# A change to a kernel

A Trainium2 kernel in Tile for eight cores. Each change is traced through the code before it is run; then its result is given, and at the end why.

## The inputs

From the reference program:

~~~python
kernel_name = 'mk_prb_d1_jaxref_r4_4ffff2'
~~~

The reference program's inputs, by name, type and shape, before any split over the cores:

~~~text
L0_attn_x: bfloat16 [16, 512, 256]
L0_attn_log_lambda: bfloat16 [64]
L0_attn_B_w: bfloat16 [64, 256]
L0_attn_C_w: bfloat16 [256, 64]
L0_attn_D_skip: bfloat16 [256]
L0_attn_ssm_norm_w: bfloat16 [256]
L0_attn_ffn_norm_w: bfloat16 [256]
L0_attn_w1: bfloat16 [688, 256]
L0_attn_w2: bfloat16 [256, 688]
L0_attn_w3: bfloat16 [688, 256]
L0_ffn_gate_w: bfloat16 [32, 256]
L0_ffn_gate_bias: bfloat16 [32]
L0_ffn_w_gate: bfloat16 [32, 128, 256]
L0_ffn_w_up: bfloat16 [32, 128, 256]
L0_ffn_w_down: bfloat16 [32, 256, 128]
L0_ffn_sh_gate: bfloat16 [256, 256]
L0_ffn_sh_up: bfloat16 [256, 256]
L0_ffn_sh_down: bfloat16 [256, 256]
~~~

## The kernel

This version passes the check below.

~~~python
import contextlib
import concourse.bass as bass
from concourse import mybir
from concourse.masks import make_identity
BF = mybir.dt.bfloat16
F32 = mybir.dt.float32
ALU = mybir.AluOpType
ACT = mybir.ActivationFunctionType
AX = mybir.AxisListType
P = 128
D = 256
NE = 32
FF = 688
NJ = 8
BLOCKS = [(0, 4), (4, 3), (7, 1)]
CORES = ("core_a", "core_b", "hbm")
LAG = [2, 2, 2]
GROUP = [list(range(8))]
def input_shard_spec():
    return {"L0_attn_x": (CORES, None, None)}
def kernel(tc, ins, outs):
    nc = tc.nc
    v, s, g, pe, sp = nc.vector, nc.scalar, nc.gpsimd, nc.tensor, nc.sync
    i = {k.replace("L0_", ""): a[tuple([slice(None)] * len(a.shape))] for k, a in ins.items()}
    out = outs[0][:, :, :].flatten_outer_dims()
    x = i["attn_x"].flatten_outer_dims()
    with contextlib.ExitStack() as st:
        const = st.enter_context(tc.sbuf_pool(name="const", bufs=1))
        wp = st.enter_context(tc.sbuf_pool(name="weights", bufs=1))
        act = st.enter_context(tc.sbuf_pool(name="act", bufs=1))
        tmp = st.enter_context(tc.sbuf_pool(name="tmp", bufs=3))
        work = st.enter_context(tc.sbuf_pool(name="work", bufs=4))
        apool = st.enter_context(tc.sbuf_pool(name="apool", bufs=16))
        cbp = st.enter_context(tc.sbuf_pool(name="cbp", bufs=8))
        dram = st.enter_context(tc.tile_pool(name="dram", bufs=1, space=bass.MemoryType.DRAM))
        pacc = st.enter_context(tc.psum_pool(name="pacc", bufs=1))
        pgu = st.enter_context(tc.psum_pool(name="pgu", bufs=4))
        psm = st.enter_context(tc.psum_pool(name="psm", bufs=2))
        swap = [0]
        def sm_tile(shape, dt, name):
            if swap[0]:
                swap[0] += 1
                return pacc.tile(shape, dt, name=name, tag=f"acc{swap[0] % 2}")
            return psm.tile(shape, dt, name=name, tag="sm")
        x_sb = act.tile([P, NJ, D], BF, name="x_sb")
        xv = x.rearrange("(j p) d -> p j d", p=P)
        order_pool = contextlib.ExitStack()
        order_pool.enter_context(tc.manual_schedule(engines={mybir.EngineType.Pool, mybir.EngineType.SP}))
        sp.dma_start(out=x_sb[:, 0, :], in_=xv[:, 0, :])
        s.dma_start(out=x_sb[:, 1, :], in_=xv[:, 1, :])
        g.dma_start(out=x_sb[:, 2:4, :], in_=xv[:, 2:4, :])
        shg = wp.tile([P, 2, 256], BF, name="shg")
        shu = wp.tile([P, 2, 256], BF, name="shu")
        shd = wp.tile([P, 2, 256], BF, name="shd")
        gT = wp.tile([P, 2, NE], BF, name="gT")
        xT = act.tile([P, 2, 1024], BF, name="xT")
        BwT = wp.tile([P, 2, 64], BF, name="BwT")
        gw = wp.tile([NE, D], BF, name="gw")
        g.dma_start(out=gw[:], in_=i["ffn_gate_w"])
        sp.dma_start_transpose(out=shg[:], in_=i["ffn_sh_gate"])
        sp.dma_start_transpose(out=shu[:], in_=i["ffn_sh_up"])
        ones = const.tile([P, 512], BF, name="ones")
        v.memset(ones[:], 1.0)
        ident = const.tile([P, P], BF, name="ident")
        make_identity(nc, ident[:])
        mhalf = const.tile([P, 4], F32, name="mhalf")
        v.memset(mhalf[:], -0.5)
        warm = const.tile([P, 1], F32, name="warm")
        s.activation(out=warm[:], in_=ones[:, 0:1], func=ACT.Silu)
        lam = const.tile([64, 1], BF, name="lam")
        bias = const.tile([P, NE], BF, name="bias")
        g.dma_start(out=bias[:], in_=i["ffn_gate_bias"].rearrange("(o e) -> o e", o=1).to_broadcast([P, NE]))
        ssw = const.tile([P, 2], BF, name="ssw")
        ffw = const.tile([P, 2], BF, name="ffw")
        dsk = const.tile([P, D], BF, name="dsk")
        ssb = const.tile([P, D], BF, name="ssb")
        ffb = const.tile([P, D], BF, name="ffb")
        Cw = wp.tile([P, 2, P], BF, name="Cw")
        w2r = wp.tile([P, 2, P], BF, name="w2r")
        bus = [act.tile([P, 4, P], BF, name=f"bus{h}") for h in range(2)]
        combs = [act.tile([P, 4, P], BF, name=f"comb{h}") for h in range(2)]
        a_tail = act.tile([P, 1, 512], BF, name="a_tail")
        w1T = wp.tile([P, 2, FF], BF, name="w1T")
        w3T = wp.tile([P, 2, FF], BF, name="w3T")
        w13 = wp.tile([P, 2, 112], BF, name="w13")
        w2T = wp.tile([P, 6, D], BF, name="w2T")
        wgv = i["ffn_w_gate"].rearrange("e i h -> (e i) h")
        wuv = i["ffn_w_up"].rearrange("e i h -> (e i) h")
        wdv = i["ffn_w_down"].rearrange("e h i -> (e h) i")
        GS = [4, 4, 8, 8, 8]
        wg, wu, wd, where, est = [], [], [], [], []
        for k, gs in enumerate(GS):
            wg.append(wp.tile([P, 2, gs * P], BF, name=f"wg{k}"))
            wu.append(wp.tile([P, 2, gs * P], BF, name=f"wu{k}"))
            wd.append(wp.tile([P, 1, gs * D], BF, name=f"wd{k}"))
            est.append(len(where))
            where += [(k, r) for r in range(gs)]
        def load_wd(k):
            e0, e1 = est[k], est[k] + GS[k]
            sp.dma_start_transpose(out=wd[k][:], in_=wdv[e0 * D:e1 * D, :])
        def load_w(k, down=True):
            e0, e1 = est[k], est[k] + GS[k]
            sp.dma_start_transpose(out=wg[k][:], in_=wgv[e0 * P:e1 * P, :])
            sp.dma_start_transpose(out=wu[k][:], in_=wuv[e0 * P:e1 * P, :])
            if k == 0:
                sp.dma_start_transpose(out=shd[:], in_=i["ffn_sh_down"])
            if down:
                load_wd(k)
        for k in range(3):
            load_w(k, down=(k < 2))
        sp.dma_start_transpose(out=BwT[:], in_=i["attn_B_w"])
        def late_weights():
            load_wd(2)
            load_w(3)
            sp.dma_start_transpose(out=xT[:, :, 512:1024], in_=x[512:1024, :])
            load_w(4)
        def ffn_weights():
            sp.dma_start_transpose(out=w1T[:], in_=i["attn_w1"])
            sp.dma_start_transpose(out=w3T[:], in_=i["attn_w3"])
        def ffn_down_weights():
            sp.dma_start_transpose(out=w2T[:, 0:5, :], in_=i["attn_w2"][:, 0:640])
        wps = pgu.tile([P, 512], F32, name="wps", tag="gu")
        def warm_up(n, w=512, after=None):
            with contextlib.ExitStack() as es:
                if after is not None:
                    es.enter_context(tc.issue_after(after.ins))
                for k in range(n):
                    ii = pe.matmul(wps[:, 0:w], lhsT=ones[:, 0:P], rhs=ones[:, 0:w], start=True, stop=True)
            return ii
        mv = const.tile([P, NJ, 2], F32, name="mv")
        rstd = const.tile([P, NJ], F32, name="rstd")
        ve = const.tile([P, NJ], F32, name="ve")
        xn = act.tile([P, NJ, D], BF, name="xn")
        xnT = act.tile([P, 2, 1024], BF, name="xnT")
        def ln_stats(j0, n, mid=None):
            bss = []
            for j in range(j0, j0 + n):
                bss.append(tmp.tile([P, 6], F32, name="bs"))
                v.bn_stats(out=bss[-1][:], in_=x_sb[:, j, :])
            for k, j in enumerate(range(j0, j0 + n)):
                v.bn_aggr(out=mv[:, j, :], in_=bss[k][:])
            js = slice(j0, j0 + n)
            if mid:
                mid()
            v.tensor_scalar_add(ve[:, js], mv[:, js, 1], 1e-5)
            g.tensor_tensor(out=rstd[:, js], in0=ve[:, js], in1=mhalf[:, 0:n], op=ALU.pow)
        def ln_apply(j0, n):
            for j in range(j0, j0 + n):
                v.tensor_scalar(out=xn[:, j, :], in0=x_sb[:, j, :], scalar1=mv[:, j, 0:1], scalar2=rstd[:, j:j + 1],
                                op0=ALU.subtract, op1=ALU.mult)
        def ln(j0, n):
            ln_stats(j0, n)
            ln_apply(j0, n)
        def transposed(dst, src, j0, n, scale=None, evac=None):
            pt = sm_tile([P, 2, n, P], BF, name="pt")
            for k in range(n):
                for c in range(2):
                    ii = pe.transpose(pt[:, c, k, :], src[:, j0 + k, c * P:(c + 1) * P], ident[:])
            for c in range(2):
                d = dst[:, c, j0 * P:(j0 + n) * P]
                sv = pt[:, c, :, :].rearrange("p a b -> p (a b)")
                if scale is not None:
                    s.activation(out=d, in_=sv, func=ACT.Copy, scale=scale[:, c:c + 1])
                else:
                    (evac[c] if evac else s.copy)(out=d, in_=sv)
            return ii
        wsum = const.tile([P, NE], F32, name="wsum")
        bias5 = const.tile([P, NE], F32, name="bias5")
        cd = [dram.tile([NE, 512], BF, name=f"cd{h}") for h in range(2)]
        BIG = 1e30
        sh3 = [P, 4, NE]
        def b3(a, n):
            return a.unsqueeze(2).to_broadcast([P, 4, n])
        def e3(a):
            return a.unsqueeze(1).to_broadcast(sh3)
        def route_steps(h):
            js = slice(4 * h, 4 * h + 4)
            R = {}
            def t(name, shape, dt=F32):
                R[name] = act.tile(shape, dt, name=f"{name}{h}", tag=f"r_{name}")
                return R[name]
            def sm():
                mw = t("mw", sh3)
                g.tensor_tensor(out=mw[:], in0=e3(wsum[:]), in1=b3(mv[:, js, 0], NE), op=ALU.mult)
            R["pre"] = sm
            def s0():
                lg = sm_tile(sh3, F32, name="lg")
                for k in range(4):
                    j = 4 * h + k
                    for c in range(2):
                        R["mm"] = pe.matmul(lg[:, k, :], lhsT=xT[:, c, j * P:(j + 1) * P], rhs=gT[:, c, :], start=(c == 0), stop=(c == 1))
                R["lg"] = lg
            def s1():
                lg = R["lg"]
                mw = R["mw"]
                v.tensor_tensor(out=mw[:], in0=lg[:], in1=mw[:], op=ALU.subtract)
                v.tensor_tensor(out=mw[:], in0=mw[:], in1=b3(rstd[:, js], NE), op=ALU.mult)
                th = t("th", sh3)
                s.activation(out=th[:], in_=mw[:], func=ACT.Tanh, scale=0.5)
                scores = t("scores", sh3)
                g.tensor_scalar(out=scores[:], in0=th[:], scalar1=0.5, scalar2=0.5, op0=ALU.mult, op1=ALU.add)
                sc = t("sc", sh3)
                v.scalar_tensor_tensor(out=sc[:], in0=th[:], scalar=0.5, in1=e3(bias5[:]), op0=ALU.mult, op1=ALU.add)
            def s2():
                scp = R["sc"][:].rearrange("p j (g a b) -> p (j g) a b", a=2, b=2)
                hi = t("hi", [P, 32, 2])
                pr = t("pr", [P, 32, 2])
                v.tensor_tensor(out=hi[:], in0=scp[:, :, :, 0], in1=scp[:, :, :, 1], op=ALU.max)
                v.tensor_tensor(out=pr[:], in0=scp[:, :, :, 0], in1=scp[:, :, :, 1], op=ALU.add)
                gs = t("gs", [P, 32])
                g2 = t("g2", [P, 32])
                v.tensor_tensor(out=gs[:], in0=hi[:, :, 0], in1=hi[:, :, 1], op=ALU.add)
                v.tensor_tensor(out=g2[:], in0=pr[:, :, 0], in1=pr[:, :, 1], op=ALU.max)
                v.tensor_tensor(out=gs[:], in0=gs[:], in1=g2[:], op=ALU.max)
                gm = t("gm", [P, 32])
                gtop = t("gtop", [P, 4, 8])
                with contextlib.ExitStack() as es:
                    if h == 0:
                        es.enter_context(tc.issue_after(last["dve"].ins))
                    for k in range(4):
                        v.max(out=gtop[:, k, :], in_=gs[:, k * 8:(k + 1) * 8])
                v.memset(gtop[:, :, 4:8], -BIG)
                for k in range(4):
                    v.match_replace(out=gm[:, k * 8:(k + 1) * 8], in_to_replace=gtop[:, k, :], in_values=gs[:, k * 8:(k + 1) * 8],
                                    imm_value=BIG)
            def s3():
                msk = t("msk", sh3)
                v.scalar_tensor_tensor(out=msk[:].rearrange("p j (g a) -> p (j g) a", a=4),
                                       in0=R["gm"][:].unsqueeze(2).to_broadcast([P, 32, 4]), scalar=BIG,
                                       in1=R["sc"][:].rearrange("p j (g a) -> p (j g) a", a=4), op0=ALU.is_equal, op1=ALU.mult)
                top = t("top", [P, 4, 8])
                mr = t("mr", sh3)
                for k in range(4):
                    v.max(out=top[:, k, :], in_=msk[:, k, :])
                for k in range(4):
                    v.match_replace(out=mr[:, k, :], in_to_replace=top[:, k, :], in_values=msk[:, k, :], imm_value=BIG)
            def s4():
                cw = t("cw", [P, 4, NE + 1])
                v.memset(cw[:, :, NE], 1e-20)
                v.scalar_tensor_tensor(out=cw[:, :, 0:NE], in0=R["mr"][:], scalar=BIG, in1=R["scores"][:], op0=ALU.is_equal, op1=ALU.mult)
                den = t("den", [P, 4])
                v.reduce_sum(out=den[:], in_=cw[:], axis=AX.X)
                v.reciprocal(den[:], den[:])
                comb = combs[h]
                R["comb"] = v.scalar_tensor_tensor(out=comb[:, :, 0:NE], in0=cw[:, :, 0:NE], scalar=2.5, in1=b3(den[:], NE), op0=ALU.mult, op1=ALU.mult)
            def s4b():
                comb = combs[h]
                cps = pgu.tile([P, 512], BF, name="cps", tag="gu") if h == 0 else sm_tile([P, 512], BF, name="cps")
                for k in range(4):
                    pe.transpose(cps[:, k * P:(k + 1) * P], comb[:, k, :], ident[:])
                cT = t("cT", [NE, 512], BF)
                s.copy(out=cT[:], in_=cps[0:NE, :])
                if h == 0:
                    for e4 in range(2):
                        tt = cbp.tile([P, 4, 512], BF, name="cb", tag="cb")
                        cbs[0, e4] = tt[:]
                        for k in range(4):
                            src = cT[e4 * 4 + k:e4 * 4 + k + 1, :]
                            g.dma_start(out=tt[:, k, :], in_=src.unsqueeze(1).to_broadcast([1, P, 512]))
                        if e4 == 0:
                            g.dma_start(out=cd[h][:], in_=cT[:])
                    g.memset(wd[2][:, 0, 0:2], 0.0)
                    late_weights()
                else:
                    g.dma_start(out=cd[h][:], in_=cT[:])
            return [s0, s1, s2, s3, s4, s4b, R]
        def load_cb(b, e4, eng):
            j0, nj = BLOCKS[b]
            T = nj * P
            t = cbp.tile([P, 2048], BF, name="cb", tag="cb")
            tv = t[:, 0:4 * T].rearrange("p (e t) -> p e t", e=4)
            h, jj = divmod(j0, 4)
            src = cd[h][e4 * 4:(e4 + 1) * 4, jj * P:jj * P + T]
            ins_ = eng.dma_start(out=tv, in_=src.unsqueeze(0).to_broadcast([P, 4, T]))
            return tv, ins_
        CwT = wp.tile([P, D], BF, name="CwT")
        dsw = const.tile([P, D], BF, name="dsw")
        lamf = const.tile([P, 1], F32, name="lamf")
        ffwf = const.tile([P, 2], F32, name="ffwf")
        v2 = const.tile([P, NJ], F32, name="v2")
        r2 = const.tile([P, NJ], F32, name="r2")
        ms = const.tile([P, NJ], F32, name="ms")
        r3 = const.tile([P, NJ], F32, name="r3")
        x2 = act.tile([P, NJ, D], F32, name="x2")
        xd = act.tile([P, 4, D], F32, name="xd")
        z = act.tile([P, NJ, D], BF, name="z")
        zT = act.tile([P, 2, 1024], BF, name="zT")
        hsT = {}
        def dsw_step():
            g.memset(lamf[64:P], 0.0)
            for h in range(2):
                g.memset(bus[h][:, :, 64:P], 0.0)
            g.tensor_tensor(out=dsw[:], in0=dsk[:], in1=ssb[:], op=ALU.mult)
        def ssm_setup():
            s.activation(out=lamf[0:64], in_=lam[:], func=ACT.Tanh, scale=0.5)
            v.tensor_scalar(out=lamf[0:64], in0=lamf[0:64], scalar1=0.5, scalar2=0.5, op0=ALU.mult, op1=ALU.add)
            for c in range(2):
                v.tensor_scalar_mul(BwT[:, c, :], BwT[:, c, :], ssw[:, c:c + 1])
            v.tensor_copy(ffwf[:], ffw[:])
            ctp = sm_tile([P, D], BF, name="ctp")
            for c in range(2):
                pe.transpose(ctp[:, c * P:(c + 1) * P], Cw[:, c, :], ident[:])
            s.copy(out=CwT[:], in_=ctp[:])
        def w2_tail():
            g.memset(w13[:, :, 48:64], 0.0)
            g.memset(w2T[:, 5, :], 0.0)
            g.memset(a_tail[:], 0.0)
            g.memset(combs[1][:, :, NE:P], 0.0)
            w2p = sm_tile([P, D], BF, name="w2p")
            for c in range(2):
                pe.transpose(w2p[:, c * P:(c + 1) * P], w2r[:, c, :], ident[:])
            s.copy(out=w2T[64:112, 5, :], in_=w2p[0:48, :])
        def w13_step():
            s.copy(out=w13[:, :, 0:48], in_=w1T[:, :, 640:FF])
            s.copy(out=w13[:, :, 64:112], in_=w3T[:, :, 640:FF])
        def r2_step(h):
            js = slice(4 * h, 4 * h + 4)
            g.tensor_tensor(out=v2[:, js], in0=rstd[:, js], in1=rstd[:, js], op=ALU.mult)
            g.tensor_tensor(out=v2[:, js], in0=v2[:, js], in1=mv[:, js, 1], op=ALU.mult)
            g.tensor_scalar(out=v2[:, js], in0=v2[:, js], scalar1=1e-6, scalar2=None, op0=ALU.add)
            g.tensor_tensor(out=r2[:, js], in0=v2[:, js], in1=mhalf[:], op=ALU.pow)
        def xd_step(h, ks=range(4)):
            for k in ks:
                j = 4 * h + k
                g.tensor_tensor(out=xd[:, j % 4, :], in0=xn[:, j, :], in1=dsw[:], op=ALU.mult)
                g.tensor_scalar(out=xd[:, j % 4, :], in0=xd[:, j % 4, :], scalar1=r2[:, j:j + 1], scalar2=None, op0=ALU.mult)
                g.tensor_tensor(out=xd[:, j % 4, :], in0=xd[:, j % 4, :], in1=xn[:, j, :], op=ALU.add)
        def scan_step(h):
            js = slice(4 * h, 4 * h + 4)
            bu = sm_tile([P, 4, 64], F32, name="bu")
            for k in range(4):
                j = 4 * h + k
                for c in range(2):
                    pe.matmul(bu[:, k, :], lhsT=xnT[:, c, j * P:(j + 1) * P], rhs=BwT[:, c, :], start=(c == 0), stop=(c == 1))
            v.tensor_tensor(out=bus[h][:, :, 0:64], in0=bu[:], in1=r2[:, js].unsqueeze(2).to_broadcast([P, 4, 64]), op=ALU.mult)
            bt = sm_tile([P, 512], BF, name="bt")
            for k in range(4):
                pe.transpose(bt[:, k * P:(k + 1) * P], bus[h][:, k, :], ident[:])
            hsT[h] = act.tile([P, 512], BF, name=f"hsT{h}")
            bts[h] = bt
            scan_piece(h, 0)
        bts = {}
        def scan_piece(h, k):
            sl = slice(k * P, (k + 1) * P)
            init = 0.0 if k == 0 else hsT[h][:, k * P - 1:k * P]
            v.tensor_tensor_scan(out=hsT[h][:, sl], data0=lamf[:].to_broadcast([P, P]), data1=bts[h][:, sl], initial=init,
                                 op0=ALU.mult, op1=ALU.add)
        def x2_step(j):
            h, k = divmod(j, 4)
            yp = sm_tile([P, D], F32, name="yp")
            pe.matmul(yp[:], lhsT=hsT[h][:, k * P:(k + 1) * P], rhs=CwT[:], start=True, stop=True)
            v.tensor_tensor(out=x2[:, j, :], in0=xd[:, j % 4, :], in1=yp[:], op=ALU.add)
            sq = tmp.tile([P, D], F32, name="sq")
            s.activation(out=sq[:], in_=x2[:, j, :], func=ACT.Square, accum_out=ms[:, j:j + 1])
        def r3_step(h):
            js = slice(4 * h, 4 * h + 4)
            g.tensor_scalar(out=ms[:, js], in0=ms[:, js], scalar1=1.0 / D, scalar2=1e-6, op0=ALU.mult, op1=ALU.add)
            g.tensor_tensor(out=r3[:, js], in0=ms[:, js], in1=mhalf[:], op=ALU.pow)
        def z_step(h, ks):
            for k in ks:
                j = 4 * h + k
                s.activation(out=z[:, j, :], in_=x2[:, j, :], func=ACT.Copy, scale=r3[:, j:j + 1])
        def dma_transposed(dst, src, j0, n):
            for j in range(j0, j0 + n):
                sp.dma_start_transpose(out=dst[:, :, j * P:(j + 1) * P], in_=src[:, j, :])
        def zf_step(ks):
            for j in ks:
                z_step(j // 4, [j % 4])
                g.tensor_tensor(out=z[:, j, :], in0=z[:, j, :], in1=ffb[:], op=ALU.mult)
                dma_transposed(zT, z, j, 1)
        def ready_step():
            jk = const.tile([1, 24], BF, name="jk")
            for k, src in enumerate((zT, xnT)):
                n = 8 if src is zT else 4
                sv = src[0:1, :, 1024 - n * P:1024].rearrange("p c (j t) -> p c j t", t=P)[:, :, :, 0]
                ii = g.tensor_copy(jk[:, 16 * k:16 * k + 2 * n].rearrange("p (c j) -> p c j", c=2), sv)
            last_pool.append(ii)
        def base_step(h):
            for k in range(4):
                j = 4 * h + k
                g.tensor_tensor(out=x2[:, j, :], in0=x2[:, j, :], in1=x_sb[:, j, :], op=ALU.add)
        units = []
        for k in range(2):
            units.append(dict(wg=lambda c, k=k: shg[:, c, k * P:(k + 1) * P], wu=lambda c, k=k: shu[:, c, k * P:(k + 1) * P],
                              wd=shd[:, k, :], src=xnT, c=None))
        for e in range(NE):
            q, r = where[e]
            units.append(dict(wg=lambda c, q=q, r=r: wg[q][:, c, r * P:(r + 1) * P], wu=lambda c, q=q, r=r: wu[q][:, c, r * P:(r + 1) * P],
                              wd=wd[q][:, 0, r * D:(r + 1) * D], src=xnT, c=e))
        for f in range(5):
            units.append(dict(wg=lambda c, f=f: w1T[:, c, f * P:(f + 1) * P], wu=lambda c, f=f: w3T[:, c, f * P:(f + 1) * P],
                              wd=w2T[:, f, :], src=zT, c=None))
        tail = dict(wg=lambda c: w13[:, c, :], wd=w2T[:, 5, :], src=zT, c=None)
        ones_ = [[u] for u in units[0:39]] + [[tail]]
        batches = {0: ones_, 1: ones_,
                   2: [units[2 + 4 * k:6 + 4 * k] for k in range(8)] + [units[0:2] + units[34:36], units[36:39], [tail]]}
        r0 = route_steps(0)
        r1 = route_steps(1)
        cbs = {}
        last_pool = []
        def cb_load(b, es, eng):
            for e4 in es:
                cbs[b, e4], ii = load_cb(b, e4, eng)
                last_pool.append(ii)
        bg = {
            (0, 1): [r0[2]],
            (0, 2): [r0[3]],
            (0, 3): [r0[4]],
            (0, 4, "post"): [r0[5], lambda: cb_load(0, range(2, 4), g)],
            (0, 5): [dsw_step, lambda: r2_step(0), lambda: xd_step(0, [0]), lambda: cb_load(0, range(4, 6), g)],
            (0, 7): [lambda: ln_stats(4, 2)],
            (0, 9): [lambda: ln_stats(6, 2), lambda: xd_step(0, [1])],
            (0, 10): [ssm_setup, lambda: cb_load(0, range(6, 8), g)],
            (0, 11): [lambda: ln_apply(4, 2)],
            (0, 12): [lambda: ln_apply(6, 2), lambda: xd_step(0, [2, 3])],
            (0, 14): [lambda: scan_step(0), r1[6]["pre"]],
            (0, 15): [lambda: scan_piece(0, 1)],
            (0, 16): [lambda: scan_piece(0, 2), lambda: dma_transposed(xnT, xn, 4, 4), ffn_weights],
            (0, 17): [lambda: scan_piece(0, 3), lambda: x2_step(0)],
            (0, 18): [lambda: x2_step(1)],
            (0, 19): [lambda: x2_step(2)],
            (0, 20): [lambda: x2_step(3)],
            (0, 21): [lambda: r2_step(1), lambda: xd_step(1, [0])],
            (0, 22): [lambda: r3_step(0), w2_tail],
            (0, 23): [r1[0], r1[1], lambda: xd_step(1, [1])],
            (0, 24): [lambda: zf_step([0]), r1[2]],
            (0, 25): [lambda: zf_step([1]), r1[3], lambda: xd_step(1, [2])],
            (0, 26): [lambda: zf_step([2])],
            (0, 27): [lambda: zf_step([3]), ffn_down_weights, lambda: xd_step(1, [3]), r1[4], r1[5]],
            (0, 28): [lambda: base_step(0)],
            (0, 29): [lambda: scan_step(1)],
            (0, 30): [lambda: scan_piece(1, 1)],
            (0, 31): [lambda: scan_piece(1, 2)],
            (0, 32): [lambda: scan_piece(1, 3), lambda: x2_step(4)],
            (0, 33): [lambda: x2_step(5), w13_step, lambda: cb_load(1, range(0, 6), g)],
            (0, 34): [lambda: x2_step(6)],
            (0, 35): [lambda: x2_step(7)],
            (0, 36): [lambda: r3_step(1)],
            (0, 37): [lambda: zf_step([4]), lambda: zf_step([5])],
            (0, 38): [lambda: zf_step([6]), lambda: zf_step([7]), lambda: cb_load(1, range(6, 8), g)],
            (0, 39): [ready_step],
            (1, 20): [lambda: cb_load(2, range(0, 8), g), lambda: base_step(1)],
        }
        def flip(dst, src, j0, n=1, eng=s.copy):
            if src is x_sb:
                pt = pgu.tile([P, 2, n, P], BF, name="ptx", tag="gu")
            else:
                pt = pacc.tile([P, 2, n, P], BF, name="ptn", tag=f"acc{j0 % 2}")
            for k in range(n):
                for c in range(2):
                    pe.transpose(pt[:, c, k, :], src[:, j0 + k, c * P:(c + 1) * P], ident[:])
            eng(out=dst[:, :, j0 * P:(j0 + n) * P], in_=pt[:].rearrange("p c n t -> p c (n t)"))
        def gtp_step():
            gtp = sm_tile([P, 2, NE], BF, name="gtp")
            for c in range(2):
                pe.transpose(gtp[:, c, :], gw[:, c * P:(c + 1) * P], ident[0:NE, 0:NE])
            s.copy(out=gT[:], in_=gtp[:])
        def ws_step():
            ws = sm_tile([P, NE], F32, name="ws")
            for c in range(2):
                pe.matmul(ws[:], lhsT=ones[:, 0:P], rhs=gT[:, c, :], start=(c == 0), stop=(c == 1))
            s.copy(out=wsum[:], in_=ws[:])
        pre0 = []
        def first(js, ks, ubs=(0, 1)):
            for j in js:
                for k in ks:
                    for ub in ubs:
                        for c in range(2):
                            pe.matmul(pre0[ub][k][:, 0, j * P:(j + 1) * P], lhsT=units[ub][("wg", "wu")[k]](c), rhs=xnT[:, c, j * P:(j + 1) * P],
                                      start=(c == 0), stop=(c == 1))
        with tc.manual_schedule(engines={mybir.EngineType.DVE, mybir.EngineType.PE, mybir.EngineType.Activation}):
            warm_up(3)
            warm_up(1, 256)
            flip(xT, x_sb, 0)
            warm_up(1, 256)
            flip(xT, x_sb, 1)
            ln_stats(0, 2)
            warm_up(1, 256)
            flip(xT, x_sb, 2, 2)
            ln_stats(2, 2, lambda: ln_apply(0, 1))
            ln_apply(1, 1)
            gtp_step()
            warm_up(1, 512)
            warm_up(1, 128)
            ws_step()
            warm_up(1, 256)
            pre0 += [[pgu.tile([P, 1, 512], F32, name=n, tag="gu") for n in ("gp", "up")] for ub in range(2)]
            flip(xnT, xn, 0)
            flip(xnT, xn, 1)
            r0[0]()
            ln_apply(2, 2)
            first([0], [0])
            flip(xnT, xn, 2)
            first([0], [1])
            flip(xnT, xn, 3)
            first([1, 2], [0, 1])
            first([3], [0, 1], [0])
            first([3], [0, 1], [1])
        r0[6]["pre"]()
        g.tensor_scalar(out=bias5[:], in0=bias[:], scalar1=0.5, scalar2=None, op0=ALU.add)
        g.dma_start(out=x_sb[:, 4:8, :], in_=xv[:, 4:8, :])
        r0[1]()
        g.dma_start(out=lam[:], in_=i["attn_log_lambda"].rearrange("(n o) -> n o", o=1))
        g.dma_start(out=ssw[:], in_=i["attn_ssm_norm_w"].rearrange("(c p) -> p c", p=P))
        g.dma_start(out=dsk[:], in_=i["attn_D_skip"].rearrange("(o e) -> o e", o=1).to_broadcast([P, D]))
        g.dma_start(out=ssb[:], in_=i["attn_ssm_norm_w"].rearrange("(o e) -> o e", o=1).to_broadcast([P, D]))
        g.memset(Cw[:, :, 64:P], 0.0)
        g.dma_start(out=Cw[:, :, 0:64], in_=i["attn_C_w"].rearrange("(c p) n -> p c n", p=P))
        g.dma_start(out=ffw[:], in_=i["attn_ffn_norm_w"].rearrange("(c p) -> p c", p=P))
        g.dma_start(out=ffb[:], in_=i["attn_ffn_norm_w"].rearrange("(o e) -> o e", o=1).to_broadcast([P, D]))
        g.memset(w2r[:, :, 48:P], 0.0)
        g.dma_start(out=w2r[:, :, 0:48], in_=i["attn_w2"].rearrange("(c p) f -> p c f", p=P)[:, :, 640:688])
        g.memset(combs[0][:, :, NE:P], 0.0)
        last = {}
        every = [act.tile([P, 8, n, D], BF, name=f"every{b}") for b, (j0, n) in enumerate(BLOCKS)]
        mine = [act.tile([P, n, D], BF, name=f"mine{b}") for b, (j0, n) in enumerate(BLOCKS)]
        pending = []
        def drain(n):
            while len(pending) > n:
                f, args = pending.pop(0)
                f(*args)
        def block(b):
            j0, nj = BLOCKS[b]
            T = nj * P
            t0 = j0 * P
            G = 512 // T
            if b == 2:
                acc = [pacc.tile([P, 2, D], F32, name=f"acc2_{k}", tag=f"acc{k}") for k in range(2)]
            elif b == 1:
                acc = [psm.tile([P, 2, D], F32, name=f"acc1_{k}", tag="sm") for k in range(2)]
                swap[0] = 1
            else:
                acc = [pacc.tile([P, 2, D], F32, name=f"acc{b}_{k}", tag=f"acc{k}") for k in range(2)]
            us = batches[b]
            nb = len(us)
            state = dict(first=True)
            def down(ub, grp, a):
                n = len(grp)
                if grp[0]["c"] is not None:
                    e = grp[0]["c"]
                    v.tensor_tensor(out=a[:, 0:n, :], in0=a[:, 0:n, :], in1=cbs[b, e // 4][:, e % 4:e % 4 + n, :], op=ALU.mult)
                for k, u in enumerate(grp):
                    lastu = ub == nb - 1 and k == len(grp) - 1
                    for jj in range(nj):
                        pe.matmul(acc[jj // 2][:, jj % 2, :], lhsT=a[:, k, jj * P:(jj + 1) * P], rhs=u["wd"],
                                  start=(state["first"] and jj % 2 == 0), stop=lastu, skip_group_check=True)
                    state["first"] = False
                if ub == nb - 1:
                    for jj in range(nj):
                        v.tensor_tensor(out=mine[b][:, jj, :], in0=acc[jj // 2][:, jj % 2, :], in1=x2[:, j0 + jj, :], op=ALU.add)
                    cc.remote_dma_broadcast_einops(every[b][:], mine[b][:], remote_sem=cc.sems[b], repeat="R p j f -> S p R j f")
            ready = []
            def finish(ub, grp, a):
                if grp[0]["c"] is not None:
                    e = grp[0]["c"]
                    v.tensor_tensor(out=a[:, 0:len(grp), :], in0=a[:, 0:len(grp), :], in1=cbs[b, e // 4][:, e % 4:e % 4 + len(grp), :], op=ALU.mult)
                ready.extend((u, a, k) for k, u in enumerate(grp))
                if ub < nb - 1:
                    return
                npair = len(ready) // 2
                assert 2 * npair == len(ready)
                for h in range(2):
                    own, oth = slice(64 * h, 64 * h + 64), slice(64 - 64 * h, 128 - 64 * h)
                    lists = [ready[0::2], ready[1::2]]
                    acc_o = psm.tile([P, D], F32, name=f"acc_o{h}", tag="sm")
                    if h == 1:
                        lists[0] = lists[0] + lists[1][-1:]
                        lists[1] = lists[1][:-1]
                    for q in range(len(lists[0])):
                        for sl, dst, ls in ((own, acc[h][:, 0, :], lists[0]), (oth, acc_o, lists[1])):
                            if q < len(ls):
                                u, a, k = ls[q]
                                pe.matmul(dst[sl, :], lhsT=a[:, k, 64 * h:64 * h + 64], rhs=u["wd"],
                                          start=q == 0, stop=q == len(ls) - 1, skip_group_check=True)
                    part = act.tile([P, D], F32, name=f"part{h}", tag="part")
                    v.tensor_tensor(out=part[own, :], in0=acc_o[oth, :], in1=x2[own, j0, :], op=ALU.add)
                    last["fin"] = v.tensor_tensor(out=mine[b][own, 0, :], in0=acc[h][own, 0, :], in1=part[own, :], op=ALU.add)
                    cc.remote_dma_broadcast_einops(every[b][own, :, 0, :], mine[b][own, 0, :], remote_sem=cc.sems[b + h], repeat="R p f -> S p R f")
            def gate_up(u, dst, k, key, lo, hi, n):
                for c in range(2):
                    pe.matmul(dst[0:n, k, lo:hi], lhsT=u[key](c), rhs=u["src"][:, c, t0 + lo:t0 + hi], start=(c == 0), stop=(c == 1))
            pre = {}
            if b == 0:
                pre.update(enumerate(pre0))
            for ub, grp in enumerate(us):
                n = len(grp)
                with contextlib.ExitStack() as es:
                    if b or ub > 3:
                        for ii in last.values():
                            es.enter_context(tc.issue_after(ii.ins))
                    for f in bg.get((b, ub), []):
                        f()
                if ub in pre:
                    gp, up = pre[ub]
                else:
                    gp = psm.tile([P, G, T], F32, name="gp", tag="sm") if b == 0 and ub in (2, 5) else pgu.tile([P, G, T], F32, name="gp", tag="gu")
                    if grp[0] is tail:
                        up = gp
                        gate_up(tail, gp, 0, "wg", 0, T, 112)
                    else:
                        up = psm.tile([P, G, T], F32, name="up", tag="sm") if b == 0 and ub in (2, 5) else pgu.tile([P, G, T], F32, name="up", tag="gu")
                        for dst, key in ((gp, "wg"), (up, "wu")):
                            for k, u in enumerate(grp):
                                gate_up(u, dst, k, key, 0, T, P)
                sg = work.tile([P, G, T], BF, name="sg", tag="sg")
                if grp[0] is tail:
                    a = a_tail[:, :, 0:T]
                    last["act"] = s.activation(out=sg[64:112, 0, :], in_=gp[0:48, 0, :], func=ACT.Silu)
                    last["dve"] = v.tensor_tensor(out=a[64:112, 0, :], in0=sg[64:112, 0, :], in1=gp[64:112, 0, :], op=ALU.mult)
                else:
                    a = apool.tile([P, G, T], BF, name="a", tag="a")
                    last["act"] = s.activation(out=sg[:, 0:n, :], in_=gp[:, 0:n, :], func=ACT.Silu)
                    with contextlib.ExitStack() as es:
                        if b == 0 and 3 <= ub < 8:
                            es.enter_context(tc.issue_after(r0[6]["comb"].ins))
                        last["dve"] = v.tensor_tensor(out=a[:, 0:n, :], in0=sg[:, 0:n, :], in1=up[:, 0:n, :], op=ALU.mult)
                pending.append((finish if b == 2 else down, (ub, grp, a)))
                for f in bg.get((b, ub, "post"), []):
                    f()
                drain(LAG[b])
        ov = out.rearrange("(r j p) d -> p r j d", r=8, p=P)
        def store_last(cc, b):
            j0, nj = BLOCKS[b]
            for h in range(2):
                own = slice(64 * h, 64 * h + 64)
                cc.wait_inc(cc.sems[b + h], 16, acquire=[every[b][own, :, 0, :]])
                ii = sp.dma_start(out=ov[own, :, j0, :], in_=every[b][own, :, 0, :])
                if h == 0:
                    tc.add_manual_dep(ii.ins, last["fin"].ins.name, mybir.DependencyInfo(mybir.DependencyClass.Sync, mybir.DependencyReason.DATA),
                                      reason="store behind the last broadcast")
        def store(cc, b, engs):
            j0, nj = BLOCKS[b]
            cc.wait_inc(cc.sems[b], 16, acquire=[every[b][:]])
            n = 8 // len(engs)
            for k, eng in enumerate(engs):
                for r in range(k * n, (k + 1) * n):
                    eng.dma_start(out=ov[:, r, j0:j0 + nj, :], in_=every[b][:, r, :, :])
        block(0)
        order_pool.close()
        tc.hold_ready_signals(GROUP, last_pool[-1].ins)
        with tc.collective(replica_groups=GROUP, shared_outs=[t[:] for t in every], sems=len(BLOCKS) + 1) as cc:
            block(1)
            block(2)
            drain(0)
            store(cc, 0, [sp])
            store(cc, 1, [sp])
            store_last(cc, 2)
~~~

## The check

Each version is built for the chip and then run in the instruction-level simulator with its race detector on. The run must end, and the outputs must be finite and agree with the reference within bounds. A version can fail by a data race, a semaphore race, a deadlock, NaN or inf, wrong values, a read of memory that it has not written, or a refusal by the build. The simulator fills memory that was never written with NaN and refuses most reads of bytes that still belong to an earlier tile. Tile gives a tile its slot at its first write; tiles of one tag take their slots in the order in which the code first writes them, while other ready work may be reordered; a deadlock over slots is found when the kernel is built. The race detector takes semaphore waits and drains, with what follows from them, as order. Queue order serves between TensorE's matmuls and transposes, except in the row-tile case below; on another engine it does not order a compute instruction's write after an earlier compute instruction's read, whatever the distance. It also counts as data races, when nothing orders them, two engines on one PSUM bank and 32-partition quadrant, reads included; two matmuls from different row tiles of one tiling mode into one bank and quadrant; and two Pool instructions in which different Q7 cores both read or both write the same 16 partitions, the cores being counted from each operand's start partition. A wait on an engine's compute instruction covers its earlier compute instructions. Most reads of SBUF or PSUM bytes last written under another tensor's name are refused, padding included.

## Change 1, to the kernel above

~~~diff
--- before.py
+++ after.py
@@ -34,7 +34,7 @@
         cbp = st.enter_context(tc.sbuf_pool(name="cbp", bufs=8))
         dram = st.enter_context(tc.tile_pool(name="dram", bufs=1, space=bass.MemoryType.DRAM))
         pacc = st.enter_context(tc.psum_pool(name="pacc", bufs=1))
-        pgu = st.enter_context(tc.psum_pool(name="pgu", bufs=4))
+        pgu = st.enter_context(tc.psum_pool(name="pgu", bufs=1))
         psm = st.enter_context(tc.psum_pool(name="psm", bufs=2))
         swap = [0]
         def sm_tile(shape, dt, name):
@@ -119,7 +119,7 @@
             sp.dma_start_transpose(out=w3T[:], in_=i["attn_w3"])
         def ffn_down_weights():
             sp.dma_start_transpose(out=w2T[:, 0:5, :], in_=i["attn_w2"][:, 0:640])
-        wps = pgu.tile([P, 512], F32, name="wps", tag="gu")
+        wps = pgu.tile([P, 512], F32, name="wps", tag="g0")
         def warm_up(n, w=512, after=None):
             with contextlib.ExitStack() as es:
                 if after is not None:
@@ -245,7 +245,7 @@
                 R["comb"] = v.scalar_tensor_tensor(out=comb[:, :, 0:NE], in0=cw[:, :, 0:NE], scalar=2.5, in1=b3(den[:], NE), op0=ALU.mult, op1=ALU.mult)
             def s4b():
                 comb = combs[h]
-                cps = pgu.tile([P, 512], BF, name="cps", tag="gu") if h == 0 else sm_tile([P, 512], BF, name="cps")
+                cps = sm_tile([P, 512], BF, name="cps")
                 for k in range(4):
                     pe.transpose(cps[:, k * P:(k + 1) * P], comb[:, k, :], ident[:])
                 cT = t("cT", [NE, 512], BF)
@@ -406,7 +406,7 @@
             (0, 1): [r0[2]],
             (0, 2): [r0[3]],
             (0, 3): [r0[4]],
-            (0, 4, "post"): [r0[5], lambda: cb_load(0, range(2, 4), g)],
+            (0, 5, "post"): [r0[5], lambda: cb_load(0, range(2, 4), g)],
             (0, 5): [dsw_step, lambda: r2_step(0), lambda: xd_step(0, [0]), lambda: cb_load(0, range(4, 6), g)],
             (0, 7): [lambda: ln_stats(4, 2)],
             (0, 9): [lambda: ln_stats(6, 2), lambda: xd_step(0, [1])],
@@ -443,7 +443,7 @@
         }
         def flip(dst, src, j0, n=1, eng=s.copy):
             if src is x_sb:
-                pt = pgu.tile([P, 2, n, P], BF, name="ptx", tag="gu")
+                pt = pgu.tile([P, 2, n, P], BF, name="ptx", tag=f"g{j0 + 1}")
             else:
                 pt = pacc.tile([P, 2, n, P], BF, name="ptn", tag=f"acc{j0 % 2}")
             for k in range(n):
@@ -484,7 +484,7 @@
             warm_up(1, 128)
             ws_step()
             warm_up(1, 256)
-            pre0 += [[pgu.tile([P, 1, 512], F32, name=n, tag="gu") for n in ("gp", "up")] for ub in range(2)]
+            pre0 += [[pgu.tile([P, 1, 512], F32, name=n, tag=f"g{2 * ub + k}") for k, n in enumerate(("gp", "up"))] for ub in range(2)]
             flip(xnT, xn, 0)
             flip(xnT, xn, 1)
             r0[0]()
@@ -519,6 +519,12 @@
             while len(pending) > n:
                 f, args = pending.pop(0)
                 f(*args)
+        def gu_tile(b, ub, k, shape):
+            name = ("gp", "up")[k]
+            if b == 0 and ub in (2, 5):
+                return psm.tile(shape, F32, name=name, tag="sm")
+            n = (0, 1, 2, 3)[2 * (ub - 3) + k] if b == 0 and ub in (3, 4) else ub % 2 + 2 * k
+            return pgu.tile(shape, F32, name=name, tag=f"g{n}")
         def block(b):
             j0, nj = BLOCKS[b]
             T = nj * P
@@ -593,12 +599,12 @@
                 if ub in pre:
                     gp, up = pre[ub]
                 else:
-                    gp = psm.tile([P, G, T], F32, name="gp", tag="sm") if b == 0 and ub in (2, 5) else pgu.tile([P, G, T], F32, name="gp", tag="gu")
+                    gp = gu_tile(b, ub, 0, [P, G, T])
                     if grp[0] is tail:
                         up = gp
                         gate_up(tail, gp, 0, "wg", 0, T, 112)
                     else:
-                        up = psm.tile([P, G, T], F32, name="up", tag="sm") if b == 0 and ub in (2, 5) else pgu.tile([P, G, T], F32, name="up", tag="gu")
+                        up = gu_tile(b, ub, 1, [P, G, T])
                         for dst, key in ((gp, "wg"), (up, "wu")):
                             for k, u in enumerate(grp):
                                 gate_up(u, dst, k, key, 0, T, P)
@@ -617,7 +623,7 @@
                 pending.append((finish if b == 2 else down, (ub, grp, a)))
                 for f in bg.get((b, ub, "post"), []):
                     f()
-                drain(LAG[b])
+                drain(LAG[b] + (b == 0 and ub == 4))
         ov = out.rearrange("(r j p) d -> p r j d", r=8, p=P)
         def store_last(cc, b):
             j0, nj = BLOCKS[b]
~~~

### Trace

1. Hunks in order.
- `pgu` goes from `bufs=4` to `bufs=1`; its one tag "gu" is split into g0 to g3.
- `wps` moves to tag g0.
- `cps` in `s4b` always comes from `sm_tile` (tag "sm", or the acc tags once `swap[0]` is set).
- The `bg` entry holding `r0[5]` (`s4b` of half 0) and `cb_load(0, range(2, 4), g)` moves from key `(0, 4, "post")` to `(0, 5, "post")`.
- `flip` of `x_sb` uses tag g{j0+1}.
- `pre0` uses g{2*ub+k}.
- `gu_tile` is new and picks "sm" or a g tag for the gate/up tiles; two call sites in `block` use it.
- The drain becomes `drain(LAG[b] + (b == 0 and ub == 4))`.

2. Bank count. Before: `pacc` has acc0 and acc1 (2 banks), `pgu` 4, `psm` 2, in all 8. After: 2 + 4 tags of one buffer + 2 = 8 of 8. Every tile fits 2 KiB: `[P, 1, 512]` F32 is 2048 B, and the widest ptx, `[P, 2, 2, P]` BF, is 1024 B. No tag name other than g0..g3 is formed, since j0 is 0, 1 or 2 in the flips of `x_sb`. Space closes.

3. Prologue slots. `wps` takes g0 at the first `warm_up`; the flips take g1 (j0=0), g2 (j0=1) and g3 (j0=2). `pre0` is gp/up of ub 0 on g0/g1 and of ub 1 on g2/g3. Could gp of ub 0 take g0 while a later warm-up still needs `wps`? The last `warm_up(1, 256)` stands before the `pre0 +=` line, and no later call is printed. The ptx tiles are read by `s.copy` inside `flip`, all earlier in the code than `first([0], [0])`. Both PE and Activation keep code order there, so each slot is released before its next owner needs it.

4. Gate/up slots in block 0, by hand.
- ub 0 and 1 use `pre0`.
- ub 2: both in "sm".
- ub 3: index 2*0+k gives g0, g1.
- ub 4: index 2+k gives g2, g3.
- ub 5: both in "sm".
- ub 6: 0+2k gives g0, g2; ub 7: g1, g3; ub 8: g0, g2.
- ub 39 (tail): gp on g1 only, with `up = gp`.

Block 1 starts with g0, g2; block 2's last trip, ub 10 (tail), uses g0. From ub 3 on, each slot's former readers are the `s.activation` and `v.tensor_tensor` of an earlier trip, so none waits on a later tile of its own tag.

5. `cps` in "sm". At `(0, 5, "post")` the two "sm" slots hold gp and up of ub 5. Their readers, the Silu and the multiplication into `a`, are emitted before the post list. The multiplication follows `r0[6]["comb"]` for ub 3 to 7, and `comb` comes from `s4` at `(0, 3)`, which needs no `cps`. So a slot frees without a cycle. `swap[0]` is still 0 in block 0.

6. The delayed drain. Does `down` find `cbs[0, 0]` when it is called? After ub 4, pending is [2, 3, 4] and `drain(3)` pops nothing. At ub 5, pending becomes [2, 3, 4, 5] after the post list has a chance to run (the append comes first, then post, then drain). `s4b` sets `cbs[0, 0]` and `cbs[0, 1]`, `cb_load` sets 2 and 3, and `drain(2)` then runs `down(2)` and `down(3)`, which use `e // 4` = 0. So no KeyError, and `apool` with 16 buffers holds one more `a` easily.

7. The move of `s4b` past other readers. What else consumes its products? `s4b` holds the only write of `cd[0]`: `g.dma_start(out=cd[h][:], in_=cT[:])` under `if e4 == 0`. Readers of `cd[0]` are the `load_cb` calls for blocks whose j0 is below 4, through `src = cd[h][e4 * 4:(e4 + 1) * 4, ...]`. For b = 0 these are: range(2, 4), now in the same post list after `s4b`; range(4, 6); range(6, 8) at `(0, 10)`. The last is after.

8. Where does range(4, 6) stand? The unchanged line is `(0, 5): [dsw_step, lambda: r2_step(0), lambda: xd_step(0, [0]), lambda: cb_load(0, range(4, 6), g)]`. The loop body runs `for f in bg.get((b, ub), []): f()` at the head of the trip, before the tiles, and `bg.get((b, ub, "post"), [])` near its end. In the version before the change, `s4b` ran at the end of ub 4 and this load at the head of ub 5, so the write preceded the read. After it, the trip ub = 5 first emits the two DMAs that read `cd[0]` rows 16..23, and only later emits the DMA that writes `cd[0]`.

9. Can anything turn that order round? Dependencies follow the traced order: at the read, no write of `cd[0]` has been traced, so no read-after-write edge exists, and the later write is ordered after the read instead. Pool is under `manual_schedule` until `order_pool.close()`, after `block(0)`, and both DMAs are issued by `g`, so the queue keeps read before write. `cd[0]` is a DRAM tile with no other writer. Its 1024-byte rows are therefore read unwritten, into `cbs[0, 4]` and `cbs[0, 5]`, which scale experts 16 to 23.

10. The form of the failure. A read of never-written bytes of a tile is certain on every schedule. A tile also gets its slot at its first write, so a read ahead of it has no slot to read from; the build may stop over that, as a refusal or as a wait for a slot whose writer is queued behind on Pool. The printed lines do not show which. If it reached execution, NaN would spread through the experts' `a`.

11. Remaining place: `late_weights` moves one trip later inside `s4b`. It loads `wd[2]`, `wg[3]` and more, first needed at expert 8 and later; `g.memset(wd[2][:, 0, 0:2], 0.0)` still precedes `load_wd(2)`. That closes.

12. Weighing. Slots, banks and drains hold together. The one fault is `cb_load(0, range(4, 6), g)` left at `(0, 5)`, ahead of the only write of `cd[0]` at `(0, 5, "post")`. The forecast is a failure by reading memory that was never written, with a stop in the build over the missing slot as the lesser alternative.

Verdict before the run: it reads memory that it has not written, or goes out of bounds (chance of passing: 3 in 100).

### Result

The version produced NaN or inf.

~~~text
concourse.bass_interp.WorkerFailure: Worker process crashed during simulation: 1 (exit code 1), 2 (exit code 1), 3 (exit code 1), 4 (exit code 1), 5 (exit code 1), 6 (exit code 1), 7 (exit code 1), 8 (exit code 1)
Worker 1 raised bass_rust.NonfiniteError: cd0_205 has 262144 nan elements, 100%
(The other workers' errors are in this exception's `raised`, and on stderr.)
~~~

## Trying a fix

Step 8 names the fault. `cd0_205` is `cd[0]`, and 262144 is P x 4 x 512, one broadcast by `load_cb` of four rows: every element NaN. The repair must put `range(4, 6)` behind `s4b`, whose new place the `cps` slots need.

~~~diff
--- before.py
+++ after.py
@@ -407,6 +407,6 @@
             (0, 2): [r0[3]],
             (0, 3): [r0[4]],
-            (0, 5, "post"): [r0[5], lambda: cb_load(0, range(2, 4), g)],
-            (0, 5): [dsw_step, lambda: r2_step(0), lambda: xd_step(0, [0]), lambda: cb_load(0, range(4, 6), g)],
+            (0, 5, "post"): [r0[5], lambda: cb_load(0, range(2, 6), g)],
+            (0, 5): [dsw_step, lambda: r2_step(0), lambda: xd_step(0, [0])],
             (0, 7): [lambda: ln_stats(4, 2)],
             (0, 9): [lambda: ln_stats(6, 2), lambda: xd_step(0, [1])],
~~~

All six reads of `cd[0]` (indices 2 to 7) now follow its write in the traced order, so each waits for it. The eight "cb" slots still hold the eight block-0 tiles, and index 4 is first used at ub 18. The remaining risk is a second fault hidden so far in the g tags or in `cps` on "sm"; the traced slot order shows no cycle there, so a pass is likely. Chance of passing: 88 in 100.

The patched version passed the check.

The run confirms that the reads of `cd[0]` now follow its write, and that the new slots build; the patched version was not run on a chip. The patch cures the fault and gives up no part of the change; the two loads only move behind the tiles of trip 5. "whose new place the `cps` slots need" is not shown: no printed run has the new slots with `s4b` left at `(0, 4, "post")`. The head of `(0, 10)` would also follow the write.

## Why change 1 failed

The rule that decides the case is that a read depends only on writes traced before it. It comes from the way dependencies are recorded, in the order in which the code emits the instructions; a write traced later can only be ordered after the read. Before the change, `s4b` under `(0, 4, "post")` stood ahead of the `(0, 5)` list, and that alone protected the read.

On a chip (not run) this would do harm, as the printed code shows: nothing reloads `cbs[0, 4]` and `cbs[0, 5]`, so experts 16 to 23 would be scaled in block 0 by whatever the DRAM held.

The trace in hindsight. The result is classed as NaN where the verdict named a read of unwritten memory (step 12: "a failure by reading memory that was never written"), and it is that same read. Steps 7 to 9 decided it.

Step 6 is false in "pending becomes [2, 3, 4, 5] after the post list has a chance to run": the append precedes the post list, as its own parenthesis says. `drain(2)` still pops 2 and 3, so nothing changes.

Step 10 left open a build stop over a missing slot; the result settles that, since the simulation ran. Its "so a read ahead of it has no slot to read from" is therefore false here: the read was built and executed, and it found the NaN fill. Its "NaN would spread through the experts' `a`" was not reached: the check stopped at the read. The slot and bank counts of steps 2 to 5 hold on recount, and the patched version passes with them.

To carry over. When a change moves a producer to a later hook of a loop trip, list every reader of each buffer it writes and compare their hooks in execution order; here the head list of trip 5 runs before its "post" list.
